# Weight abs-mean loads moved from the sync queue to the scalar queue, with the abs-mean, second-half x and last weight-quantisation schedules respaced

A Trainium2 kernel in raw Bass for eight cores, reviewed for correctness before it was run.

## The reference

~~~python
import numpy as np
import jax
import jax.numpy as jnp
def _softmax(x, axis=-1):
    return jax.nn.softmax(x, axis=axis)
def _gelu(x):
    return jax.nn.gelu(x, approximate=True)
def _silu(x):
    return jax.nn.silu(x)
def _sigmoid(x):
    return jax.nn.sigmoid(x)
def _layernorm(x, axis=-1, eps=1e-5):
    m = jnp.mean(x, axis=axis, keepdims=True)
    v = jnp.var(x, axis=axis, keepdims=True)
    return (x - m) / jnp.sqrt(v + eps)
def _scatter_add(tgt, idx, src, axis=0):
    return tgt.at[idx].add(src)
def _segment_sum(src, seg, n):
    return jax.ops.segment_sum(src, seg, n)
kernel_name = 'mk_recurrent_d1_jaxref_2048_cbf732'
def setup_inputs(seed: int = 0):
    np.random.seed(seed)
    _w = jnp.asarray
    def _L0_attn_setup():
        import jax, jax.numpy as jnp
        import numpy as np
        D_MODEL = 2048
        NHEAD = 16
        LN_EPS = 1e-05
        key = jax.random.key(seed)
        ks = jax.random.split(key, 6)
        scale = 1.0 / np.sqrt(D_MODEL)
        return {'x': jax.random.normal(ks[0], (4, 4096, D_MODEL), dtype=jnp.float32), 'Wq': jax.random.normal(ks[1], (D_MODEL, D_MODEL), dtype=jnp.float32) * scale, 'Wv': jax.random.normal(ks[2], (D_MODEL, D_MODEL), dtype=jnp.float32) * scale, 'Wg': jax.random.normal(ks[3], (D_MODEL, D_MODEL), dtype=jnp.float32) * scale, 'Wo': jax.random.normal(ks[4], (D_MODEL, D_MODEL), dtype=jnp.float32) * scale, 'beta': jnp.full((NHEAD,), -0.2, dtype=jnp.float32), 'ln_g': jnp.ones((D_MODEL,), dtype=jnp.float32), 'ln_b': jnp.zeros((D_MODEL,), dtype=jnp.float32)}
    _L0_attn_in = _L0_attn_setup()
    def _L0_ffn_setup():
        import jax, jax.numpy as jnp
        import numpy as np
        DIM = 2048
        INNER = 4 * DIM
        EPS = 1e-05
        def simple_rms_norm(x):
            d = x.shape[-1]
            n = jnp.linalg.norm(x, axis=-1, keepdims=True)
            return x / jnp.maximum(n, 1e-12) * jnp.sqrt(jnp.asarray(d, x.dtype))
        def activation_quant(x):
            scale = 127.0 / jnp.clip(jnp.max(jnp.abs(x), axis=-1, keepdims=True), EPS)
            return jnp.clip(jnp.round(x * scale), -128, 127) / scale
        def weight_quant(w):
            scale = 1.0 / jnp.clip(jnp.mean(jnp.abs(w)), EPS)
            return jnp.clip(jnp.round(w * scale), -1, 1) / scale
        def ste(x, q):
            return x + jax.lax.stop_gradient(q - x)
        def bitlinear158(x, w):
            xn = simple_rms_norm(x)
            xq = ste(xn, activation_quant(xn))
            wq = ste(w, weight_quant(w))
            return jnp.einsum('bsi,oi->bso', xq, wq)
        key = jax.random.key(seed)
        k1, k2, k3 = jax.random.split(key, 3)
        x = jax.random.normal(k1, (4, 2048, DIM), dtype=jnp.float32)
        w1 = jax.random.normal(k2, (INNER, DIM), dtype=jnp.float32) * DIM ** (-0.5)
        w2 = jax.random.normal(k3, (DIM, INNER), dtype=jnp.float32) * INNER ** (-0.5)
        return {'x': x, 'w1': w1, 'w2': w2}
    _L0_ffn_in = _L0_ffn_setup()
    _d = {
        "L0_attn_x": _L0_attn_in["x"],
        "L0_attn_Wq": _L0_attn_in["Wq"],
        "L0_attn_Wv": _L0_attn_in["Wv"],
        "L0_attn_Wg": _L0_attn_in["Wg"],
        "L0_attn_Wo": _L0_attn_in["Wo"],
        "L0_attn_beta": _L0_attn_in["beta"],
        "L0_attn_ln_g": _L0_attn_in["ln_g"],
        "L0_attn_ln_b": _L0_attn_in["ln_b"],
        "L0_ffn_w1": _L0_ffn_in["w1"],
        "L0_ffn_w2": _L0_ffn_in["w2"],
    }
    _x0 = _d["L0_attn_x"]
    _d["L0_attn_x"] = jax.random.normal(jax.random.fold_in(jax.random.key(seed), 1), (2, 16384, 2048), dtype=_x0.dtype)
    del _x0
    return _d
def reference(L0_attn_x, L0_attn_Wq, L0_attn_Wv, L0_attn_Wg, L0_attn_Wo, L0_attn_beta, L0_attn_ln_g, L0_attn_ln_b, L0_ffn_w1, L0_ffn_w2):
    def _L0_attn_ref(x, Wq, Wv, Wg, Wo, beta, ln_g, ln_b):
        import jax, jax.numpy as jnp
        import numpy as np
        D_MODEL = 2048
        NHEAD = 16
        LN_EPS = 1e-05
        B, S, D = x.shape
        H = NHEAD
        Dh = D // H
        q = (x @ Wq).reshape(B, S, H, Dh)
        v = (x @ Wv).reshape(B, S, H, Dh)
        lam = jax.nn.sigmoid(beta)[None, :, None]
        v_t = jnp.moveaxis(v, 1, 0)
        def step(prev, vt):
            new = lam * prev + vt
            return (new, new)
        _, rest = jax.lax.scan(step, v_t[0], v_t[1:])
        states = jnp.concatenate([v_t[:1], rest], axis=0)
        states = jnp.moveaxis(states, 0, 1)
        y = (q * states).reshape(B, S, D)
        mu = jnp.mean(y, axis=-1, keepdims=True)
        var = jnp.var(y, axis=-1, keepdims=True)
        y = (y - mu) * jax.lax.rsqrt(var + LN_EPS) * ln_g + ln_b
        gate = jax.nn.silu(x @ Wg)
        y = y * gate
        return y @ Wo
    def _L0_ffn_ref(x, w1, w2):
        import jax, jax.numpy as jnp
        import numpy as np
        DIM = 2048
        INNER = 4 * DIM
        EPS = 1e-05
        def simple_rms_norm(x):
            d = x.shape[-1]
            n = jnp.linalg.norm(x, axis=-1, keepdims=True)
            return x / jnp.maximum(n, 1e-12) * jnp.sqrt(jnp.asarray(d, x.dtype))
        def activation_quant(x):
            scale = 127.0 / jnp.clip(jnp.max(jnp.abs(x), axis=-1, keepdims=True), EPS)
            return jnp.clip(jnp.round(x * scale), -128, 127) / scale
        def weight_quant(w):
            scale = 1.0 / jnp.clip(jnp.mean(jnp.abs(w)), EPS)
            return jnp.clip(jnp.round(w * scale), -1, 1) / scale
        def ste(x, q):
            return x + jax.lax.stop_gradient(q - x)
        def bitlinear158(x, w):
            xn = simple_rms_norm(x)
            xq = ste(xn, activation_quant(xn))
            wq = ste(w, weight_quant(w))
            return jnp.einsum('bsi,oi->bso', xq, wq)
        h = jax.nn.gelu(bitlinear158(x, w1), approximate=False)
        h = jax.nn.gelu(h, approximate=False)
        return bitlinear158(h, w2)
    x = L0_attn_x
    xn = _layernorm(x, axis=-1)
    s = _L0_attn_ref(xn, L0_attn_Wq, L0_attn_Wv, L0_attn_Wg, L0_attn_Wo, L0_attn_beta, L0_attn_ln_g, L0_attn_ln_b)
    g = _silu(_L0_ffn_ref(xn, L0_ffn_w1, L0_ffn_w2))
    x = x + s * g
    return x
~~~

## The kernel before

This version passed the check below.

Parts that the change does not touch are left out, as marked.

~~~python
import numpy as np
import ml_dtypes
import concourse.bass as bass
import concourse.mybir as mybir
from concourse.bass_utils import run_bass_kernel_spmd
from contextlib import ExitStack
F32 = mybir.dt.float32
BF16 = mybir.dt.bfloat16
FP8 = mybir.dt.float8e4
I32 = mybir.dt.int32
AF = mybir.ActivationFunctionType
ALU = mybir.AluOpType
AX = mybir.AxisListType
D = 2048
INNER = 8192
NCORE = 8
TOK = 4096
PREF = 12288
NPT = PREF // 128
NT = 512
LN_EPS = 1e-5
SQD = 45.254833995939045
SQI = 90.50966799187809
Q, GV, GG, GO = 0, 1, 2, 3
ABS_SHARE = {0: 24, 1: 90, 2: 100, 3: 42}
QUANT_SHARE = {0: 36, 1: 20, 2: 20, 3: 32, 4: 20}
EARLY = 8
NE = EARLY // 2
SPLIT = 5
EARLY_AT = (0, 4, 10)
HR = 64 + EARLY
class Tally:
    def __init__(self, sem, table):
        self.sem, self.n, self.table = sem, 0, table
    def up(self, *name, k=1):
        self.n += k
        if name:
            self.table[name] = self.n
        return k
    def mark(self, *name):
        self.table[name] = self.n
    def at(self, *name):
        return self.table.get(name, 1)
def share(total, s, steps=64):
    return range(total * s // steps, total * (s + 1) // steps)
ABS_BASE = {0: 0, 1: 24, 2: 114, 3: 214}
QUANT_BASE = {0: 0, 1: 36, 2: 56, 3: 76, 4: 108}
def abs_share(st, s):
    if st == 0:
        return [ABS_BASE[0] + g for g in share(ABS_SHARE[0], s - 48, 16)] if s >= 48 else []
    return [ABS_BASE[st] + g for g in share(ABS_SHARE[st], s)]
PREF_HOME = [0, 1, 2, 3, 0, 1, 2, 3, 0, 1, 2, 4, 0, 1, 2, 4, 0, 1, 4, 0, 1, 4, 0, 1]
def slot_step(k):
    return 16 + (k - 12) * 30 // 12
def slot_at(s):
    return [k for k in range(12, 25) if slot_step(k) == s]
def home_before(g):
    old = [i for i in range(g) if PREF_HOME[i] == PREF_HOME[g]]
    return old[-1] if old else -1
def o0_step(i):
    return 5 + i * 58 // 63
def o0_chunks(s):
    return [divmod(i + 64, 16) for i in range(64) if o0_step(i) == s]
def quant_steps(st, s):
    if st == Q:
        return share(QUANT_SHARE[Q], s, 56) if s < 56 else []
    return share(QUANT_SHARE[st], s)
def ring_attn(hf, st, c):
    return 64 * hf + 16 * st + c
def ring_up(b, k):
    if b == 0:
        return 128 + k
    if k >= NE:
        return 192 + 88 * (b - 1) + k
    return 160 + k if b == 1 else 224 + 88 * (b - 2) + k
def ring_down(b, r):
    if b == 0:
        return 160 + NE + r
    return 224 + 88 * (b - 1) + (NE if b < 7 else 0) + r
PASSES = ("M2", "M5", "M4", "M3", "M1", "M6", "M7")
COMBO = {"M2": 0, "M5": 1, "M1": 2, "M6": 3, "M7": 4}
T_PAIR = {2: ((1, 0), (0, 0), -1), 3: ((0, 1), (1, 1), -1), 4: ((0, 0), (1, 1), 1),
          5: ((0, 0), (0, 1), 1), 6: ((1, 0), (1, 1), 1)}
W_PAIR = ((2, 3, 1), (0, 1, 1), (0, 3, 1), (2, 0, -1), (1, 3, -1))
QUADRANT = ((1, 0), (0, 1), (1, 1), (0, 0))
# ... lines 86 to 90 left out
QUADS = ((0,), (1, 2), (3, 4), (5,))
# ... lines 92 to 112 left out
def _program(nc, tables):
    def dt(name, shape, dtyp, kind):
        return nc.dram_tensor(name, shape, dtyp, kind=kind).ap()
# ... lines 116 to 132 left out
    with ExitStack() as ctx:
# ... lines 134 to 137 left out
        OX, OY, ORING, OZ = 0, 65536, 131072, 147456
        OXT, OROW, OMACC, OBG, OQST, OP, OSM = 163840, 172032, 176128, 178176, 194560, 198656, 206848
# ... lines 140 to 149 left out
        macc = [at("macc0", 512, F32, OMACC), at("macc1", 512, F32, OP + 4096)]
        bg = [at(f"bg{i}", 1024, F32, OBG + 4096 * i) for i in range(4)]
        bgi = [at(f"bgi{i}", 1024, I32, OBG + 4096 * i) for i in range(4)]
        pf = [[at(f"pf{h}{j}", 2048, BF16, home + 4096 * j) for j in range(4)]
# ... lines 154 to 205 left out
        MEAN = small("MEAN", 32)
        VAR = small("VAR", 32)
        RS = small("RS", 32)
        AQ = small("AQ", 32)
# ... lines 210 to 222 left out
        BASE = [small(f"BASE{i}", 64, BF16) for i in range(2)]
# ... lines 224 to 228 left out
        ps = [ctx.enter_context(nc.psum_tensor(f"ps{i}", [128, 512], F32)) for i in range(8)]
        def tally(name):
            return Tally(ctx.enter_context(nc.semaphore(name)), tables.setdefault(name, {}))
        T = tally("t_done")
        V = tally("v_done")
        S = tally("s_done")
        CL = tally("consts_loaded")
        XS = [tally(f"x_loaded{i}") for i in range(4)]
        XT = [tally(f"xt_loaded{i}") for i in range(4)]
        XP = [tally(f"xq_loaded{i}") for i in range(4)]
        P = tally("p_done")
        PF = [[tally(f"pref_loaded{h}{j}") for j in range(4)] for h in range(5)]
        BG = [tally(f"bg_loaded{i}") for i in range(4)]
        RG = [tally(f"ring_loaded{i}") for i in range(4)]
        RF = [tally(f"wq_loaded{i}") for i in range(4)]
        QS = [tally(f"quant_stored{i}") for i in range(2)]
        SS = [tally(f"s_stored{i}") for i in range(2)]
        XR = [tally(f"res_loaded{i}") for i in range(4)]
        SI = [tally(f"s_loaded{i}") for i in range(4)]
        OS = [tally(f"out_stored{i}") for i in range(4)]
        CI = [tally(f"quad_loaded{i}") for i in range(4)]
        CS = [tally(f"combo_stored{i}") for i in range(4)]
# ... lines 251 to 269 left out
        def e2_half(th):
            return e2b[:, 256 * th:256 * th + 256].rearrange("p (o t) -> p o t", o=1).broadcast_to([128, 2, 256])
        def bg_src(g):
            i, hh = g // 2, g % 2
            if i < 64:
# ... lines 275 to 288 left out
        def sync(b):
            def load_x(n, m):
                i = 4 * n + m
                if n == 4 and m < 2:
                    b.wait_ge(V.sem, V.at("yg", 0, 63))
                elif i >= 4:
                    b.wait_ge(V.sem, V.at("xst", i - 4 if i < 6 else i - 2))
                r = 512 * n + 128 * m
                k = xs_at(i)
                b.dma_start(out=xs[k][:, :], in_=x_d[r:r + 128, :]).then_inc(XS[k].sem, XS[k].up("x", i, k=16))
            def load_xt(n, c):
                i = 16 * n + c
                if i >= 4:
                    b.wait_ge(P.sem, P.at("xn", i - 4))
                    b.wait_ge(S.sem, S.at("xsq", i - 4))
                b.dma_start(out=xt[i % 4][:, :], in_=xT_d[n, c]).then_inc(XT[i % 4].sem, XT[i % 4].up("xt", i, k=16))
            def load_xq(blk, c):
                i = 128 + 16 * blk + c
                if i < 132:
                    b.wait_ge(P.sem, P.at("xn", i - 4))
                else:
                    b.wait_ge(V.sem, V.at("xqi", i - 4))
                b.wait_ge(S.sem, S.at("xq", i - 4) if i >= 132 else S.at("xsq", i - 4))
                b.dma_start(out=xt[i % 4][:, :], in_=xT_d[blk, c]).then_inc(XT[i % 4].sem, XT[i % 4].up("xt", i, k=16))
            def load_bg(g, k):
                if g < 4:
                    b.wait_ge(T.sem, T.at("pz", 22))
                elif g < 260:
                    b.wait_ge(S.sem, S.at("abs", g - 4))
                else:
                    b.wait_ge(V.sem, V.at("qf", g - 4))
                b.dma_start(out=bg[g % 4][:, :], in_=bg_src(k)).then_inc(BG[g % 4].sem, BG[g % 4].up("bg", g, k=16))
            def store_quant(j):
                b.wait_ge(V.sem, V.at("quant", j))
                b.dma_start(out=quant_dst(j), in_=qst[j % 2][:, :]).then_inc(QS[j % 2].sem, QS[j % 2].up("q", j, k=16))
            def load_pair(j):
                if j >= 2:
                    store_quant(j - 2)
                for hh in range(2):
                    load_bg(256 + 2 * j + hh, 2 * j + hh)
            for m in range(4):
                load_x(0, m)
            for dst, src in ((ident, ident_i), (iota, iota_i), (beta, beta_i), (lng, lng_i), (lnb, lnb_i)):
                b.dma_start(out=dst[:, :], in_=src).then_inc(CL.sem, CL.up(k=16))
            b.dma_start(out=id16[0:16, :], in_=id16_i).then_inc(CL.sem, CL.up("all", k=16))
            for n in range(4):
                for c in range(16):
                    load_xt(n, c)
                    if n < 3 and c in (1, 2, 5, 8):
                        load_x(n + 1, (1, 2, 5, 8).index(c))
            for s in range(48, 64):
                for g in abs_share(0, s):
                    load_bg(g, g)
            for st in (GV, GG, GO):
                for s in range(64):
                    for g in abs_share(st, s):
                        load_bg(g, g)
                    if st == GO:
                        if s < 4:
                            load_x(4, s)
                            load_xt(4, s)
                        for n, c in o0_chunks(s):
                            if (n, c) < (7, 12):
                                load_xt(n + (c + 4) // 16, (c + 4) % 16)
                            if n < 7 and c in (1, 2, 5, 8):
                                load_x(n + 1, (1, 2, 5, 8).index(c))
            for st in range(4):
                for s in range(64):
                    for j in quant_steps(st, s):
                        load_pair(QUANT_BASE[st] + j)
                    if st == GO and s % 2 == 1:
                        load_xq(s // 32, (s // 2) % 16)
            b.wait_ge(QS[0].sem, QS[0].at("q", 62))
            b.wait_ge(QS[1].sem, QS[1].at("q", 63))
            def load_ring(r, src):
                b.wait_ge(T.sem, T.at("blk", r - 4))
                b.dma_start(out=wf[r % 4][:, :], in_=src).then_inc(RF[r % 4].sem, RF[r % 4].up("w", r, k=16))
            for blk in range(8):
                for k in range(0 if blk == 0 else NE, 32):
                    load_ring(ring_up(blk, k), wq1_d[k])
                    if blk == 0 and k >= 3:
                        for j in share(QUANT_SHARE[4], k - 3, 32):
                            load_pair(QUANT_BASE[4] + j)
                if blk == 0:
                    for k in range(29, 32):
                        for j in share(QUANT_SHARE[4], k, 32):
                            load_pair(QUANT_BASE[4] + j)
                    store_quant(126)
                    store_quant(127)
                if blk < 7:
                    for k in range(NE):
                        load_ring(ring_up(blk + 1, k), wq1_d[k])
                if blk == 0:
                    for i in range(2):
                        b.wait_ge(QS[i].sem, QS[i].at("q", 126 + i))
                if blk == 0:
                    for r in range(32):
                        load_ring(ring_down(0, r), wq2_d[r])
                for r in range(56 if blk else 0):
                    m, qd = PASSES[r // 8], r % 8
                    if m in COMBO:
                        if blk == 1:
                            i = (5 * qd + COMBO[m]) % 4
                            b.wait_ge(CS[i].sem, CS[i].at("c", qd, COMBO[m]))
                        load_ring(ring_down(blk, r), wqs_d[COMBO[m], qd])
                    else:
                        load_ring(ring_down(blk, r), wq2_d[quad_tile(qd, 3 if m == "M4" else 0)])
            for i in range(4):
                b.wait_ge(OS[i].sem, OS[i].at("o", 7, 12 + i))
        def pool(b):
# ... lines 399 to 403 left out
            def load_pref(g):
                old = home_before(g)
                if old >= 0:
                    b.wait_ge(T.sem, T.at("pz", old))
                elif PREF_HOME[g] == 4:
                    b.wait_ge(V.sem, V.at("xst", 15))
                for i in range(4 * g, 4 * g + 4):
                    t, sem = pref(i)
                    b.dma_start(out=t[:, :], in_=xp_d[128 * i:128 * i + 128, :]).then_inc(sem.sem, sem.up("p", i, k=16))
            def x_norm(n, c):
                i = 16 * n + c
                b.wait_ge(V.sem, V.at("xc", i))
                if n >= 4 and c == 0:
                    b.wait_ge(T.sem, T.at("mm", 0, GG, 60 + n - 4))
                b.tensor_tensor(xn_at(c, n % 4), xt[i % 4][:, :], rsb[:, :], ALU.mult).then_inc(P.sem, P.up("xn", i))
            def add_sum(hf, s):
# ... lines 420 to 451 left out
            for r in range(16, 19):
                load_w(0, GV, r - 16)
            for k in range(16, 128):
                if k + 3 < 128:
                    load_w((k + 3) // 64, (k + 3) // 16 % 4, (k + 3) % 16)
                hf, st, c = k // 64, k // 16 % 4, k % 16
                if st == GV:
                    for s in range(4 * c, 4 * c + 4):
                        add_sum(hf, s)
                        if c > 0:
                            add_square(hf, s)
                if st == GO:
                    if hf == 0:
                        for s in range(4 * c, 4 * c + 4):
                            for xnn, xc in o0_chunks(s):
                                x_norm(xnn, xc)
                    b.wait_ge(S.sem, S.at("ev", hf, GO, 4 * c + 3))
                    b.dma_start(out=s_d[hf, c], in_=sst[c % 2][:, :]
                                ).then_inc(SS[c % 2].sem, SS[c % 2].up("s", hf, c, k=16))
# ... lines 471 to 561 left out
        def vector(b):
# ... lines 563 to 685 left out
            def pref_part(k, q):
                if q == 0:
                    if k > 0:
                        pref_var(k - 1)
                    if k < 24:
                        pref_expc(k)
                elif q == 1:
                    if k > 0:
                        pref_bias(k - 1)
                    if k < 24:
                        pref_stats(k, 0)
                elif q == 3 and k < 24:
                    pref_stats(k, 1)
            def q_rows(blk, banks):
# ... lines 700 to 703 left out
            def q_chunk(blk, c):
                i = 128 + 16 * blk + c
                X = XT[i % 4] if blk < 2 else XP[i % 4]
# ... lines 707 to 749 left out
            def quant_pair(j):
# ... lines 751 to 757 left out
                V.mark("quant", j)
            def quant_share(st, s, n=64):
                for j in (quant_steps(st, s) if n == 64 else share(QUANT_SHARE[st], s, n)):
                    quant_pair(QUANT_BASE[st] + j)
            for hf in range(2):
                if hf == 1:
                    b.wait_ge(S.sem, S.at("abs", 255))
                    own()
                    b.reduce_sum(wcol[:, 0:1], absw[:, 0:128], AX.X).then_inc(V.sem, V.up())
# ... lines 767 to 773 left out
                    for s in range(64):
                        if s == 0:
                            x_final(7, 5)
                            own()
                            b.tensor_scalar(E1[:, :], E1[:, :], wcol[:, 2:3], None, ALU.mult).then_inc(V.sem, V.up("e1"))
                        quant_share(Q, s)
                for s, (c, n) in enumerate(steps(hf, GV)):
                    if hf == 0 and n == 0:
                        b.wait_ge(T.sem, T.at("carry", c))
                        own()
                        b.tensor_copy(carry[:, c:c + 1], ps[4][:, c:c + 1]).then_inc(V.sem, V.up("carry", c))
                    b.wait_ge(T.sem, T.at("mm", hf, GV, s))
                    b.wait_ge(S.sem, S.at("ev", hf, Q, 63))
                    if hf == 1 and s < 2:
# ... lines 788 to 796 left out
                    if hf == 1:
                        quant_share(GV, s)
                for n in range(4):
                    b.wait_ge(T.sem, T.at("ymean", hf, n))
# ... lines 801 to 813 left out
                def gated(s):
                    c1, n1 = divmod(s, 4)
                    b.wait_ge(S.sem, S.at("ev", hf, GG, s))
                    b.wait_ge(V.sem, V.at("nrm2", hf, s))
                    b.scalar_tensor_tensor(y_at(c1, n1), nrmt[s % 2][:, :], lnb[:, c1:c1 + 1], gate[s % 4][:, :],
                                           ALU.add, ALU.mult).then_inc(V.sem, V.up("yg", hf, s))
                for s, (c, n) in enumerate(steps(hf, GG)):
                    own()
                    b.tensor_tensor(nrmt[s % 2][:, :], y_at(c, n), tok(sumy, n), ALU.subtract
# ... lines 823 to 830 left out
                    if hf == 1:
                        quant_share(GG, s)
                gated(63)
                for s in range(64):
# ... lines 835 to 845 left out
                    else:
                        if s in (3, 36):
                            q_rows(s // 32, (5, 6, 7))
                        if s % 2 == 1 and s > 3:
                            k = (s - 5) // 2
                            q_chunk(k // 16, k % 16)
                        quant_share(GO, s)
            for k in (30, 31):
                q_chunk(1, k % 16)
# ... lines 855 to 863 left out
            def up_stats(blk, ic):
# ... lines 865 to 873 left out
                if blk > 0 and ic == 0:
                    b.tensor_copy(hsum[p][:, :], hsq[i % 2][:, :]).then_inc(V.sem, V.up("acc", blk, ic))
                elif blk > 0:
                    b.tensor_tensor(hsum[p][:, :], hsum[p][:, :], hsq[i % 2][:, :], ALU.add
                                    ).then_inc(V.sem, V.up("acc", blk, ic))
# ... lines 879 to 888 left out
            def combo(qd, piece):
# ... lines 890 to 896 left out
                if q == 0:
                    if 5 * qd + i >= 4:
                        b.wait_ge(CS[k].sem, CS[k].at("c", (5 * qd + i - 4) // 5, (5 * qd + i - 4) % 5))
                    elif qd + i == 0:
                        for h in range(2):
                            b.wait_ge(QS[h].sem, QS[h].at("q", 126 + h))
# ... lines 903 to 971 left out
                t_ops(blk, 5, 0, 16)
                b.wait_ge(T.sem, T.at("pass", blk, 4))
                for i in range(4):
                    b.tensor_tensor(part(d, i), part(d, i), ps[i][:, :], ALU.add).then_inc(V.sem, V.up())
                    b.tensor_tensor(part(c11, i), part(c11, i), ps[i][:, :], ALU.add).then_inc(V.sem, V.up("m1", blk))
                t_ops(blk, 5, 16, 32)
                t_ops(blk, 6, 0, 16)
                b.wait_ge(T.sem, T.at("pass", blk, 5))
                for i in range(4):
                    out_unit(blk, 8 + i, ps[4 + i][:, :], part(d, i))
                t_ops(blk, 6, 16, 32)
                b.wait_ge(T.sem, T.at("pass", blk, 6))
                for i in range(4):
                    out_unit(blk, 12 + i, ps[i][:, :], part(c11, i))
                V.mark("c11", blk)
            for blk in range(8):
                for ic in range(EARLY if blk else 0, 64):
                    up_scale(blk, ic)
                    if ic >= (EARLY + 2 if blk else 2):
                        up_stats(blk, ic - 2)
                    if blk == 0 and ic % 2 == 1:
                        quant_share(4, ic // 2, 32)
                    if blk == 1:
                        qd, pieces = combo_at(ic)
                        for piece in pieces:
                            combo(qd, piece)
                    if 1 <= blk < 7:
                        if ic == q_row_step(blk) + 1:
                            q_rows(blk + 1, (4, 5, 6) if blk == 1 else (0, 1, 2))
                        for k in range(16):
                            if q_step(blk, k) == ic:
                                q_chunk(blk + 1, k)
                up_stats(blk, 62)
                up_stats(blk, 63)
                if blk < 7:
                    up_scale(blk + 1, 0)
                    up_scale(blk + 1, 1)
                b.wait_ge(T.sem, T.at("hfin", blk))
                own()
                b.reduce_max(fh[:, 0:4], ps[0][:, :].rearrange("p (m f) -> p m f", m=4), AX.X).then_inc(V.sem, V.up())
                b.tensor_copy(fh[:, 4:8], ps[1][:, 0:4]).then_inc(V.sem, V.up())
                own()
# ... lines 1014 to 1060 left out
        def scalar(b):
# ... lines 1062 to 1107 left out
            def pref_part(k, q):
                if q == 0 and k > 0:
                    pref_ln(k - 1)
                elif q == 1 and k > 0:
                    pref_base(k - 1)
                if k < 24:
                    pref_pass(k, q)
            def evac(hf, st, s, c, n, bank):
                b.wait_ge(T.sem, T.at("mm", hf, st, s))
                if st == Q:
                    if hf == 1 and s == 0:
                        b.wait_ge(T.sem, T.at("mm", 0, GO, 63))
                    b.activation(y_at(c, n), ps[bank][:, :], AF.Copy).then_inc(S.sem, S.up("ev", hf, st, s))
                elif st == GG:
                    if s >= 4:
                        b.wait_ge(V.sem, V.at("yg", hf, s - 4))
                    elif s == 0:
                        b.wait_ge(V.sem, V.at("kept", hf, 15))
                    b.activation(gate[s % 4][:, :], ps[bank][:, :], AF.Silu).then_inc(S.sem, S.up("ev", hf, st, s))
                else:
                    if n == 0 and c >= 2:
                        b.wait_ge(SS[c % 2].sem, SS[c % 2].at("s", hf, c - 2))
                    elif n == 0:
                        b.wait_ge(V.sem, V.at("yg", hf, 63))
                    b.activation(sst[c % 2][:, 512 * n:512 * n + 512], ps[bank][:, :], AF.Copy
                                 ).then_inc(S.sem, S.up("ev", hf, st, s))
            def absmean(st, s):
                for g in abs_share(st, s):
                    b.wait_ge(BG[g % 4].sem, BG[g % 4].at("bg", g))
                    b.activation(bg[g % 4][:, :], bg[g % 4][:, :], AF.Abs, accum_out=absw[:, g:g + 1]
                                 ).then_inc(S.sem, S.up("abs", g))
            def quant_scale(st, s, n=64):
                for j in (quant_steps(st, s) if n == 64 else share(QUANT_SHARE[st], s, n)):
                    j += QUANT_BASE[st]
                    for g in (256 + 2 * j, 257 + 2 * j):
                        b.wait_ge(BG[g % 4].sem, BG[g % 4].at("bg", g))
                        if g == 256:
                            b.wait_ge(V.sem, V.at("wscale"))
                        b.activation(bgi[g % 4][:, :], bg[g % 4][:, :], AF.Copy,
                                     scale=wcol[:, 4:5] if j < 64 else wcol[:, 5:6]).then_inc(S.sem, S.up("qs", g))
            order = q0_steps()
            x_rs(0)
            for n in range(4):
                for c in range(16):
                    x_sq(n, c)
                    if c < 15 and c % 5 < 4:
                        pref_part(3 * n + c // 5, c % 5)
                    if n > 0 and c in (2, 4, 6, 8):
                        s = 4 * (n - 1) + (2, 4, 6, 8).index(c)
# ... lines 1157 to 1184 left out
            def q_conv(blk, c):
                i = 128 + 16 * blk + c
                b.wait_ge(V.sem, V.at("xqi", i))
                if blk < 2 and c == 0:
                    b.wait_ge(T.sem, T.at("mm", 1, GG, 63))
                b.activation(xq[blk % 2][:, 512 * c:512 * c + 512], xti[i % 4][:, :], AF.Copy
                             ).then_inc(S.sem, S.up("xq", i))
            for hf in range(2):
                if hf == 1:
                    for s, (c, n) in enumerate(steps(1, Q)):
# ... lines 1195 to 1197 left out
                        if s >= 2:
                            quant_scale(Q, s - 2)
                for s, (c, n) in enumerate(steps(hf, GV)):
                    b.wait_ge(V.sem, V.at("y", hf, s))
                    if s >= 6:
# ... lines 1203 to 1208 left out
                        b.activation(sqt[s % 2][:, :], y_at(c, n), AF.Square).then_inc(S.sem, S.up("ysq", hf, s))
                    if hf == 0:
                        absmean(GV, s)
                    else:
                        quant_scale(GV, s)
                for s, (c, n) in enumerate(steps(hf, GG)):
                    evac(hf, GG, s, c, n, s % 4)
                    if s == 3:
                        for k in range(4):
                            b.wait_ge(V.sem, V.at("yvar", hf, k))
                            b.activation(tok(sumq, k), tok(sumq, k), AF.Ln, bias=eps).then_inc(S.sem, S.up())
                            own()
                            b.activation(tok(sumq, k), tok(sumq, k), AF.Exp, scale=-0.5).then_inc(S.sem, S.up("yrs", hf, k))
                    if hf == 0:
                        absmean(GG, s)
                    else:
                        quant_scale(GG, s)
                for s, (c, n) in enumerate(steps(hf, GO)):
                    evac(hf, GO, s, c, n, s % 4)
                    if hf == 0:
                        if s == 4:
                            x_rs(4)
                        for xnn, xc in o0_chunks(s):
                            x_sq(xnn, xc)
                            if xnn > 4 and xc == 3:
                                x_nrm(xnn - 1)
                            if xnn < 7 and xc == 11:
                                x_rs(xnn + 1)
                        absmean(GO, s)
                    else:
                        if s % 2 == 1 and s > 3:
                            k = (s - 5) // 2
                            q_conv(k // 16, k % 16)
                        quant_scale(GO, s)
            for k in (30, 31):
                q_conv(1, k % 16)
            def square(blk, ic):
                i = 64 * blk + ic
                b.wait_ge(S.sem, S.at("h", i))
                if i >= 2:
                    b.wait_ge(V.sem, V.at("acc", (i - 2) // 64, (i - 2) % 64))
                    if i < 66:
                        b.wait_ge(P.sem, P.at("hsum", i - 2))
                b.activation(hsq[i % 2][:, :], h_at(blk, ic), AF.Square).then_inc(S.sem, S.up("hsq", i))
            def up_act(blk, ic):
                i = 64 * blk + ic
                b.wait_ge(V.sem, V.at("u", blk, ic))
                if i >= 2:
                    b.wait_ge(S.sem, S.at("h", i - 2))
                b.activation(g1[i % 2][:, :], ut[i % 2][:, :], AF.Gelu).then_inc(S.sem, S.up("g1", i))
                if ic > 0 and not (blk and ic == EARLY):
                    square(blk, ic - 1)
                b.wait_ge(S.sem, S.at("g1", i))
                b.activation(h_at(blk, ic), g1[i % 2][:, :], AF.Gelu).then_inc(S.sem, S.up("h", i))
                if ic == 63:
                    square(blk, ic)
            for blk in range(8):
                for ic in range(EARLY if blk else 0, 64):
                    up_act(blk, ic)
                    if blk == 0 and ic % 2 == 1:
                        quant_scale(4, ic // 2, 32)
                    if 1 <= blk < 7:
                        for k in range(16):
                            if q_step(blk, k) == ic:
                                q_conv(blk + 1, k)
                if blk < 7:
                    up_act(blk + 1, 0)
                    up_act(blk + 1, 1)
                b.wait_ge(V.sem, V.at("hn2", blk))
                b.activation(fh[:, 8:16], fh[:, 0:8], AF.Sqrt).then_inc(S.sem, S.up("hnrm", blk))
                if blk < 7:
                    for ic in range(2, SPLIT):
                        up_act(blk + 1, ic)
                for n in range(128 if blk else 64):
                    if blk < 7 and n in EARLY_AT:
                        up_act(blk + 1, SPLIT + EARLY_AT.index(n))
                    for p, at_n, dst in ((0, 90, m2), (1, 122, m5)):
                        if n == at_n:
                            b.wait_ge(T.sem, T.at("pass", blk, p))
                            for i in range(4):
                                b.activation(dst[blk % 2][:, 512 * i:512 * i + 512], ps[4 * p + i][:, :], AF.Copy
# ... lines 1290 to 1311 left out
        def tensor(b):
# ... lines 1313 to 1340 left out
            def project(hf, st, s, c, n, bank):
                r = ring_attn(hf, st, c)
                src = y_at if st == GO else xn_at
                b.wait_ge(RG[r % 4].sem, RG[r % 4].at("w", r))
                for dc in range(16):
# ... lines 1346 to 1390 left out
            for hf in range(2):
                if hf == 1:
                    for s, (c, n) in enumerate(steps(1, Q)):
                        if s == 1:
# ... lines 1395 to 1397 left out
                            x_maxes(7, 5)
                        b.wait_ge(S.sem, S.at("ev", 1, Q, s - 4) if s >= 4 else S.at("ev", 0, GO, 60 + s))
                        b.wait_ge(P.sem, P.at("xn", 16 * (4 + n) + 15))
                        project(1, Q, s, c, n, s % 4)
                for s, (c, n) in enumerate(steps(hf, GV)):
                    r = ring_attn(hf, GV, c)
                    if s >= 4:
                        b.wait_ge(V.sem, V.at("scan", hf, s - 4))
# ... lines 1406 to 1408 left out
                    if hf == 0 and n == 0:
# ... lines 1410 to 1415 left out
                        mm.then_inc(T.sem, T.up("carry", c))
                    project(hf, GV, s, c, n, s % 4)
                for s, (c, n) in enumerate(steps(hf, GG)):
                    if s >= 4:
                        b.wait_ge(S.sem, S.at("ev", hf, GG, s - 4))
                    else:
                        b.wait_ge(V.sem, V.at("scan", hf, 60 + s))
                    project(hf, GG, s, c, n, s % 4)
                    if s == 2:
                        for k in range(4):
                            b.wait_ge(P.sem, P.at("sumy", hf, 60 + k))
                            b.matmul(ps[4 + k][:, :], ones[:, :], tok(sumy, k), start=True, stop=True
                                     ).then_inc(T.sem, T.up("ymean", hf, k))
                    if s == 3:
                        for k in range(4):
                            b.wait_ge(P.sem, P.at("sumq", hf, 60 + k))
                            b.wait_ge(V.sem, V.at("ymean", hf, k))
                            b.matmul(ps[4 + k][:, :], ones[:, :], tok(sumq, k), start=True, stop=True
                                     ).then_inc(T.sem, T.up("ymsq", hf, k))
                for s, (c, n) in enumerate(steps(hf, GO)):
                    if hf == 0:
                        if s == 5:
                            x_rows(4, (6, 7))
                        for xnn, xc in o0_chunks(s):
                            if xnn > 4 and xc == 0:
                                x_maxes(xnn - 1, 5)
                            if xnn < 7 and xc == 15:
                                x_rows(xnn + 1, (6, 7))
                    elif s in (2, 34):
                        q_rows(s // 32, (5, 6, 7))
                    b.wait_ge(S.sem, S.at("ev", hf, GO, s - 4) if s >= 4 else S.at("ev", hf, GG, 60 + s))
                    if c == 0:
                        b.wait_ge(V.sem, V.at("yg", hf, 60 + n))
                    project(hf, GO, s, c, n, s % 4)
            def up(blk, ic):
                r = ring_up(blk, ic // 2)
                bank = up_bank(blk, ic)
                if ic >= EARLY + 4 or 4 <= ic < EARLY:
                    b.wait_ge(V.sem, V.at("u", blk, ic - 4))
                elif ic >= EARLY and blk == 0:
                    b.wait_ge(S.sem, S.at("ev", 1, GO, 60 + ic - EARLY))
                elif ic >= EARLY and blk == 1:
                    b.wait_ge(V.sem, V.at("v", 0, 8 + ic - EARLY))
                elif ic >= EARLY:
                    b.wait_ge(V.sem, V.at("sum", blk - 1, 8 + ic - EARLY))
                elif blk == 0:
                    b.wait_ge(V.sem, V.at("qrow", 1, 2))
                elif blk == 1:
                    b.wait_ge(V.sem, V.at("u", 0, EARLY - 4 + ic))
                elif blk == 2:
                    b.wait_ge(V.sem, V.at("qrow", 2, 2))
                else:
# ... lines 1468 to 1478 left out
            def down_fast(blk):
                for p in range(7):
                    if p == 0:
                        b.wait_ge(V.sem, V.at("e2", blk))
                    elif p == 1 and blk < 7:
                        b.wait_ge(V.sem, V.at("u", blk + 1, EARLY - 1))
                    elif p == 2:
                        b.wait_ge(S.sem, S.at("m2", blk))
                    elif p == 3:
                        b.wait_ge(S.sem, S.at("m5", blk))
                    elif p == 4:
                        b.wait_ge(V.sem, V.at("c21", blk))
                    elif p == 5:
                        b.wait_ge(V.sem, V.at("c12", blk))
                    elif p == 6:
                        b.wait_ge(V.sem, V.at("m1", blk))
                    for qd in range(8):
# ... lines 1496 to 1498 left out
                        for kc in range(8 * a, 8 * a + 8):
                            if p == 0:
                                src = h_at(blk, kc)[:, 0:256]
                            elif p == 1:
                                src = h_at(blk, 32 + kc)[:, 256:512]
                            else:
                                src = t_at(32 * (p - 2) + kc)
                            if pz == 0 and p < 2:
                                b.wait_ge(S.sem, S.at("hq", blk, 32 * p + kc))
                            elif pz == 0:
                                b.wait_ge(V.sem, V.at("t", blk, p, kc))
                            for j in range(4):
# ... lines 1511 to 1516 left out
            for blk in range(8):
# ... lines 1518 to 1549 left out
                for pz in range(0 if blk else 4):
                    if pz == 0:
                        b.wait_ge(V.sem, V.at("e2", 0))
                    elif pz == 1:
                        b.wait_ge(V.sem, V.at("u", 1, EARLY - 1))
                    else:
# ... lines 1556 to 1585 left out
def _blocks(W):
    K, M = W.shape
# ... lines 1588 to 1622 left out
~~~

## The change

The 256 weight tiles read for the mean of absolute values are now loaded by the scalar engine, which also consumes them, three tiles ahead of use. That leaves the sync queue free to fetch the second half of x without queuing behind those loads. The abs-mean work shifts out of the output projection into the value and gate projections, and the second-half normalisation starts four steps later. The last 20 quantisation pairs are packed into the first 26 weight steps of the up projection, so they finish earlier.

~~~diff
--- before.py
+++ after.py
@@ -21,9 +21,9 @@
 LN_EPS = 1e-5
 SQD = 45.254833995939045
 SQI = 90.50966799187809
 Q, GV, GG, GO = 0, 1, 2, 3
-ABS_SHARE = {0: 24, 1: 90, 2: 100, 3: 42}
+ABS_SHARE = {0: 24, 1: 96, 2: 106, 3: 30}
 QUANT_SHARE = {0: 36, 1: 20, 2: 20, 3: 32, 4: 20}
 EARLY = 8
 NE = EARLY // 2
 SPLIT = 5
@@ -42,9 +42,9 @@
     def at(self, *name):
         return self.table.get(name, 1)
 def share(total, s, steps=64):
     return range(total * s // steps, total * (s + 1) // steps)
-ABS_BASE = {0: 0, 1: 24, 2: 114, 3: 214}
+ABS_BASE = {0: 0, 1: 24, 2: 120, 3: 226}
 QUANT_BASE = {0: 0, 1: 36, 2: 56, 3: 76, 4: 108}
 def abs_share(st, s):
     if st == 0:
         return [ABS_BASE[0] + g for g in share(ABS_SHARE[0], s - 48, 16)] if s >= 48 else []
@@ -57,9 +57,9 @@
 def home_before(g):
     old = [i for i in range(g) if PREF_HOME[i] == PREF_HOME[g]]
     return old[-1] if old else -1
 def o0_step(i):
-    return 5 + i * 58 // 63
+    return 9 + i * 54 // 63
 def o0_chunks(s):
     return [divmod(i + 64, 16) for i in range(64) if o0_step(i) == s]
 def quant_steps(st, s):
     if st == Q:
@@ -310,11 +310,9 @@
                     b.wait_ge(V.sem, V.at("xqi", i - 4))
                 b.wait_ge(S.sem, S.at("xq", i - 4) if i >= 132 else S.at("xsq", i - 4))
                 b.dma_start(out=xt[i % 4][:, :], in_=xT_d[blk, c]).then_inc(XT[i % 4].sem, XT[i % 4].up("xt", i, k=16))
             def load_bg(g, k):
-                if g < 4:
-                    b.wait_ge(T.sem, T.at("pz", 22))
-                elif g < 260:
+                if g < 260:
                     b.wait_ge(S.sem, S.at("abs", g - 4))
                 else:
                     b.wait_ge(V.sem, V.at("qf", g - 4))
                 b.dma_start(out=bg[g % 4][:, :], in_=bg_src(k)).then_inc(BG[g % 4].sem, BG[g % 4].up("bg", g, k=16))
@@ -335,15 +333,10 @@
                 for c in range(16):
                     load_xt(n, c)
                     if n < 3 and c in (1, 2, 5, 8):
                         load_x(n + 1, (1, 2, 5, 8).index(c))
-            for s in range(48, 64):
-                for g in abs_share(0, s):
-                    load_bg(g, g)
-            for st in (GV, GG, GO):
+            for st in (GO,):
                 for s in range(64):
-                    for g in abs_share(st, s):
-                        load_bg(g, g)
                     if st == GO:
                         if s < 4:
                             load_x(4, s)
                             load_xt(4, s)
@@ -365,15 +358,12 @@
                 b.dma_start(out=wf[r % 4][:, :], in_=src).then_inc(RF[r % 4].sem, RF[r % 4].up("w", r, k=16))
             for blk in range(8):
                 for k in range(0 if blk == 0 else NE, 32):
                     load_ring(ring_up(blk, k), wq1_d[k])
-                    if blk == 0 and k >= 3:
-                        for j in share(QUANT_SHARE[4], k - 3, 32):
+                    if blk == 0 and 3 <= k < 29:
+                        for j in share(QUANT_SHARE[4], k - 3, 26):
                             load_pair(QUANT_BASE[4] + j)
                 if blk == 0:
-                    for k in range(29, 32):
-                        for j in share(QUANT_SHARE[4], k, 32):
-                            load_pair(QUANT_BASE[4] + j)
                     store_quant(126)
                     store_quant(127)
                 if blk < 7:
                     for k in range(NE):
@@ -988,10 +978,10 @@
                 for ic in range(EARLY if blk else 0, 64):
                     up_scale(blk, ic)
                     if ic >= (EARLY + 2 if blk else 2):
                         up_stats(blk, ic - 2)
-                    if blk == 0 and ic % 2 == 1:
-                        quant_share(4, ic // 2, 32)
+                    if blk == 0 and ic % 2 == 1 and ic < 52:
+                        quant_share(4, ic // 2, 26)
                     if blk == 1:
                         qd, pieces = combo_at(ic)
                         for piece in pieces:
                             combo(qd, piece)
@@ -1130,10 +1120,19 @@
                     elif n == 0:
                         b.wait_ge(V.sem, V.at("yg", hf, 63))
                     b.activation(sst[c % 2][:, 512 * n:512 * n + 512], ps[bank][:, :], AF.Copy
                                  ).then_inc(S.sem, S.up("ev", hf, st, s))
+            def load_abs(g):
+                if g < 4:
+                    b.wait_ge(T.sem, T.at("pz", 22))
+                else:
+                    b.wait_ge(S.sem, S.at("abs", g - 4))
+                b.dma_start(out=bg[g % 4][:, :], in_=bg_src(g)).then_inc(BG[g % 4].sem, BG[g % 4].up("bg", g, k=16))
             def absmean(st, s):
                 for g in abs_share(st, s):
+                    if g + 3 < 256:
+                        for k in range(0 if g == 0 else g + 3, g + 4):
+                            load_abs(k)
                     b.wait_ge(BG[g % 4].sem, BG[g % 4].at("bg", g))
                     b.activation(bg[g % 4][:, :], bg[g % 4][:, :], AF.Abs, accum_out=absw[:, g:g + 1]
                                  ).then_inc(S.sem, S.up("abs", g))
             def quant_scale(st, s, n=64):
@@ -1225,9 +1224,9 @@
                         quant_scale(GG, s)
                 for s, (c, n) in enumerate(steps(hf, GO)):
                     evac(hf, GO, s, c, n, s % 4)
                     if hf == 0:
-                        if s == 4:
+                        if s == 8:
                             x_rs(4)
                         for xnn, xc in o0_chunks(s):
                             x_sq(xnn, xc)
                             if xnn > 4 and xc == 3:
@@ -1264,10 +1263,10 @@
                     square(blk, ic)
             for blk in range(8):
                 for ic in range(EARLY if blk else 0, 64):
                     up_act(blk, ic)
-                    if blk == 0 and ic % 2 == 1:
-                        quant_scale(4, ic // 2, 32)
+                    if blk == 0 and ic % 2 == 1 and ic < 52:
+                        quant_scale(4, ic // 2, 26)
                     if 1 <= blk < 7:
                         for k in range(16):
                             if q_step(blk, k) == ic:
                                 q_conv(blk + 1, k)
@@ -1433,9 +1432,9 @@
                             b.matmul(ps[4 + k][:, :], ones[:, :], tok(sumq, k), start=True, stop=True
                                      ).then_inc(T.sem, T.up("ymsq", hf, k))
                 for s, (c, n) in enumerate(steps(hf, GO)):
                     if hf == 0:
-                        if s == 5:
+                        if s == 9:
                             x_rows(4, (6, 7))
                         for xnn, xc in o0_chunks(s):
                             if xnn > 4 and xc == 0:
                                 x_maxes(xnn - 1, 5)
~~~

## The check

The check is the build for the chip, then a run in the instruction-level simulator with its race detector on. The run must end, and the outputs must be finite and agree with the reference within bounds. The ways it can end:

A. it passes
B. a data race: two accesses to the same memory (SBUF, PSUM or DRAM) that nothing orders, a PSUM bank conflict among them
C. a semaphore race: a wait that different increments can meet, or an increment or clear that is not ordered with a wait and can change what the wait sees
D. deadlock or hang: instructions wait on each other for ever, whether the build finds the cycle, the simulator stops, or the run times out
E. NaN or inf turns up in an output or on the way
F. wrong values: finite, but they differ from the reference by more than the check allows
G. a read of memory that was never written or still holds another tile's data, or an access out of bounds
H. the build refuses the kernel: no space, an operand or instruction that the hardware rules do not allow, or a check of the builder such as low-precision accumulation
I. the chip stops the program with an error

## The review, before the run

**Shares.** 24+96+106+30 = 256, and the bases 0, 24, 120, 226 match, so `absw` still gets every column once. `load_abs` covers 0..3 at g=0, then g+3 up to 255 at g=252. Each tile is loaded exactly once.

**bg buffers.** A load of g overwrites `bg[g % 4]` only after `S.at("abs", g - 4)`, whose activation was issued earlier on the same engine. The first four loads keep the `T.at("pz", 22)` wait that protects the aliased prefix tiles. The old first `absmean` depended on `pz` 22 through its load, so no new cycle comes from that wait. Sync's first quant loads (256..259) wait for abs 252..255. Safe.

**x loads on sync.** The abs waits no longer pace them. `load_x(4, 0)` still waits for `V.at("yg", 0, 63)` ahead of everything else in that loop. `load_xt` waits for `xn` and `xsq` of i-4, and later x loads wait for `xst`. No ordering appears to have rested on the removed waits.

**o0 schedule.** `9 + i * 54 // 63` runs from 9 to 63 and places all 64 chunks.
- Two chunks share a step at (0,1), (7,8), (14,15) and so on. None crosses a 16-chunk boundary.
- `x_rs(4)` at scalar step 8 precedes `x_rows(4)` at tensor step 9.
- For block 5, `x_rs` falls at step 18, `x_rows` at 21, the first chunk at 22.
- Pool at c=5 may block on chunk 16. It has already issued weights through c=8, so tensor can reach step 21. Safe.
- The vector lines for this stage are not shown, but vector gates no projection step between 5 and 8.

**Last quant share.** `share(20, s, 26)` for s=0..25 covers 20 pairs on sync (k=3..28), scalar and vector (odd ic up to 51). A store of j-2 waits for vector work at least two shares back, and ring loads through k are already issued. No cycle. `store_quant(126)` and `store_quant(127)` still close the list.

**BG counts: least trust.** Every BG semaphore now has two issuers. `Tally.up` does `self.n += k` and records `self.table[name] = self.n`, so recorded values follow the order in which the engine functions are built, not execution order. Previously sync issued all BG loads, 0..255 then 256..511, so both orders agreed. Now sync issues only `load_bg(256 + 2 * j + hh, ...)`, and scalar issues 0..255 from `load_abs`.

The functions are defined in the order sync, pool, vector, scalar, tensor. The calls themselves are in lines left out, and the change does not touch them. If they follow definition order, sync's 256 loads count first, 64 per semaphore:
- ("bg", 256) is recorded as 16, and BG[0] ends at n = 1024.
- Scalar's g=0 load is then recorded as 1040, and g=4 as 1056.

At run time scalar issues loads 0..3, which raise each BG semaphore by 16. It then executes `b.wait_ge(BG[g % 4].sem, BG[g % 4].at("bg", g))` for g=0, needing 1040. The other 1024 would have to come from sync's quant loads. The first of those waits for abs 252, which scalar can only produce after passing this wait. Scalar stops around step 48 of the first Q stage, and every engine waiting on its evacuations stops behind it. A second build pass reproduces the same numbers.

Other loads split between queues have a semaphore set per issuer: XT with XP, and RG with RF. BG was not split. If scalar were built before sync, the counts would be 16..1024 and then 1040 onward. Load 256 is ordered behind abs 252, so that case has neither a semaphore race nor a deadlock. The forecast therefore rests on the build order, and definition order is the likelier one.

**Numerics.** The same tiles feed the same accumulations, and values are unchanged if the kernel ends.

Chances: A 0.37, B 0.04, C 0.05, D 0.48, E 0.01, F 0.02, G 0.01, H 0.02, I 0.00.

Forecast: D

## The result

The version deadlocked.

~~~text
DeadlockException: Deadlock detected!
simulate(): machine quiescent with 5 timeline(s) still parked — deadlock:
  core 0 I-22442: parked on SemWait { wait: SyncWait { sync_type: semaphore, id: 137, ant_name: Some("bg_loaded0"), wait_mode: sem_ge_imm, wait_value: Some(1040), wait_reg: None }, receive_overhead_ns: 4 }
  core 0 I-3205: parked on SemWait { wait: SyncWait { sync_type: semaphore, id: 100, ant_name: Some("t_done"), wait_mode: sem_ge_imm, wait_value: Some(164), wait_reg: None }, receive_overhead_ns: 8 }
  core 0 I-33670: parked on SemWait { wait: SyncWait { sync_type: semaphore, id: 102, ant_name: Some("s_done"), wait_mode: sem_ge_imm, wait_value: Some(345), wait_reg: None }, receive_overhead_ns: 12 }
  core 0 I-432: parked on SemWait { wait: SyncWait { sync_type: semaphore, id: 101, ant_name: Some("v_done"), wait_mode: sem_ge_imm, wait_value: Some(1132), wait_reg: None }, receive_overhead_ns: 0 }
  core 0 I-7897: parked on SemWait { wait: SyncWait { sync_type: semaphore, id: 100, ant_name: Some("t_done"), wait_mode: sem_ge_imm, wait_value: Some(173), wait_reg: None }, receive_overhead_ns: 11 }
  Core 0: DVE waits for PE, PE waits for ACT, ACT waits for SP, SP waits for DVE.
  Core 0: DVE is stuck at I-7897 (EventSemaphore, just before kernel.py:739): t_done (Sem100) is 161 and must be >= 173. PE I-33687 (Matmult, kernel.py:1345) would add 1, but comes 17 instructions after I-33670, where PE is stuck; 1488 more instructions would add to it.
  Core 0: PE is stuck at I-33670 (EventSemaphore, just before kernel.py:1345): s_done (Sem102) is 343 and must be >= 345. ACT I-22443 (Activation, kernel.py:1136) would add 1, but comes 1 instruction after I-22442, where ACT is stuck; 3882 more instructions would add to it.
  Core 0: ACT is stuck at I-22442 (EventSemaphore, just before kernel.py:1136): bg_loaded0 (Sem137) is 16 and must be >= 1040. SP I-657 (DMACopy, kernel.py:318) would add 16, but comes 225 instructions after I-432, where SP is stuck; 126 more instructions would add to it.
  Core 0: SP is stuck at I-432 (EventSemaphore, just before kernel.py:298): v_done (Sem101) is 763 and must be >= 1132. DVE I-7898 (TensorCopy, kernel.py:739) would add 1, but comes 1 instruction after I-7897, where DVE is stuck; 5745 more instructions would add to it.
  Core 0: PL is stuck at I-3205 (EventSemaphore, just before kernel.py:393): t_done (Sem100) is 161 and must be >= 164. PE I-33687 (Matmult, kernel.py:1345) would add 1, but comes 17 instructions after I-33670, where PE is stuck; 1488 more instructions would add to it.
~~~

## The repair

A later version passed the same check. Against the failing version:

~~~diff
--- before.py
+++ after.py
@@ -232,18 +232,19 @@
         T = tally("t_done")
         V = tally("v_done")
         S = tally("s_done")
         CL = tally("consts_loaded")
         XS = [tally(f"x_loaded{i}") for i in range(4)]
         XT = [tally(f"xt_loaded{i}") for i in range(4)]
         XP = [tally(f"xq_loaded{i}") for i in range(4)]
         P = tally("p_done")
         PF = [[tally(f"pref_loaded{h}{j}") for j in range(4)] for h in range(5)]
+        BA = [tally(f"abs_loaded{i}") for i in range(4)]
         BG = [tally(f"bg_loaded{i}") for i in range(4)]
         RG = [tally(f"ring_loaded{i}") for i in range(4)]
         RF = [tally(f"wq_loaded{i}") for i in range(4)]
         QS = [tally(f"quant_stored{i}") for i in range(2)]
         SS = [tally(f"s_stored{i}") for i in range(2)]
         XR = [tally(f"res_loaded{i}") for i in range(4)]
         SI = [tally(f"s_loaded{i}") for i in range(4)]
         OS = [tally(f"out_stored{i}") for i in range(4)]
         CI = [tally(f"quad_loaded{i}") for i in range(4)]
@@ -1120,25 +1121,25 @@
                     elif n == 0:
                         b.wait_ge(V.sem, V.at("yg", hf, 63))
                     b.activation(sst[c % 2][:, 512 * n:512 * n + 512], ps[bank][:, :], AF.Copy
                                  ).then_inc(S.sem, S.up("ev", hf, st, s))
             def load_abs(g):
                 if g < 4:
                     b.wait_ge(T.sem, T.at("pz", 22))
                 else:
                     b.wait_ge(S.sem, S.at("abs", g - 4))
-                b.dma_start(out=bg[g % 4][:, :], in_=bg_src(g)).then_inc(BG[g % 4].sem, BG[g % 4].up("bg", g, k=16))
+                b.dma_start(out=bg[g % 4][:, :], in_=bg_src(g)).then_inc(BA[g % 4].sem, BA[g % 4].up("bg", g, k=16))
             def absmean(st, s):
                 for g in abs_share(st, s):
                     if g + 3 < 256:
                         for k in range(0 if g == 0 else g + 3, g + 4):
                             load_abs(k)
-                    b.wait_ge(BG[g % 4].sem, BG[g % 4].at("bg", g))
+                    b.wait_ge(BA[g % 4].sem, BA[g % 4].at("bg", g))
                     b.activation(bg[g % 4][:, :], bg[g % 4][:, :], AF.Abs, accum_out=absw[:, g:g + 1]
                                  ).then_inc(S.sem, S.up("abs", g))
             def quant_scale(st, s, n=64):
                 for j in (quant_steps(st, s) if n == 64 else share(QUANT_SHARE[st], s, n)):
                     j += QUANT_BASE[st]
                     for g in (256 + 2 * j, 257 + 2 * j):
                         b.wait_ge(BG[g % 4].sem, BG[g % 4].at("bg", g))
                         if g == 256:
                             b.wait_ge(V.sem, V.at("wscale"))
~~~

## Which parts matter

Each of these was run through the same check:

- only the part of the repair at lines 241 to 241 (from `BG = [tally(f"bg_loaded{i}") for i in range(4)]`) of the failing version: deadlocked, as before
- the repair without its part at lines 1129 to 1129 (from `b.dma_start(out=bg[g % 4][:, :], in_=bg_src(g)).then_inc(BG[g % 4].sem`) of the failing version: deadlocked, as before
- the repair without its part at lines 1135 to 1135 (from `b.wait_ge(BG[g % 4].sem, BG[g % 4].at("bg", g))`) of the failing version: deadlocked, as before

## Why

**The lines.** `load_abs`, new on the scalar queue, ends in `.then_inc(BG[g % 4].sem, BG[g % 4].up("bg", g, k=16))`. Sync's `load_bg` raises the same four semaphores. `Tally.up` does `self.n += k` and `self.table[name] = self.n`, so each value is fixed in the order the engine functions are built, whatever order the loads run in.

**The arithmetic.** Sync now issues only tiles 256 to 511. That is 64 loads on `BG[0]`, or 64 × 16 = 1024. Scalar's load of g = 0 is recorded next, as 1024 + 16 = 1040. The tool shows exactly this wait: `bg_loaded0 (Sem137) is 16 and must be >= 1040`. The 16 is scalar's own load of tile 0, already landed. The 1040 also shows that all of sync's loads were counted before scalar's first.

The tool reports SP I-657 and 126 more instructions that would add to it. That is 127, or 64 sync loads and 63 further scalar loads.

**Code order.**
- On scalar, the wait for tile 0 precedes its Abs activation (line 1136) and every later load and evacuation.
- On sync, `load_x(4, 0)` in the `GO` loop precedes every `load_bg`. From its wait to the end of that loop there are 4 × 5 + 60 × 3 + 12 × 2 = 224 instructions, then one wait, then the first `load_bg` DMA. That is 225 on, as the tool says of I-657 after I-432. So I-432 is the wait on `V.at("yg", 0, 63)`.
- On vector, the `yg` products of half 0 come after the point where vector is parked.

**The cycle.** Scalar waits for sync's quantisation loads. Sync waits for vector's `yg`, vector waits for tensor (`t_done` 161 of 173), and tensor waits for scalar (`s_done` 343 of 345). Pool is parked on `t_done` and is not in the cycle. Had sync passed I-432, its wait before load 256 would still need `S.at("abs", 252)`, which scalar cannot reach.

**The repair.** It adds four semaphores, `BA`. `load_abs` raises them and `absmean` waits on them. `BA` now has scalar as its only issuer and `BG` has sync, so recorded and executed orders agree. Tile 0 is recorded as 16 on `BA[0]`, and tile 256 as 16 on `BG[0]`. This is a cure, since each wait now names the load it is meant for.

The runs show that the changes at lines 1129 and 1135 are both needed; leaving out the declaration alone was not run, but both lines use the name it defines.
- The declaration alone deadlocks, because nothing uses it.
- Without line 1129, `absmean` waits on a `BA` semaphore that nothing raises; the missing table entry gives a wait of 1.
- Without line 1135, it waits for 1 on a `BG` that only sync raises, and sync's first such load still waits for abs 252.

The last two explanations are read from the code, as no messages are printed for those runs.

The new shares and bases, `o0_step`, the shifts of `x_rs(4)` and `x_rows(4)`, and the 26-step packing stay unchanged in the passing version. They are not the cause.

**Not settled.** The names behind `t_done` 173 and `s_done` 345 are in lines left out. Lowering scalar's waits on the shared `BG` by hand would not be enough: `("bg", 256)` would still be recorded as 16, a count that scalar's own tile-0 load already meets (not run).

## On a chip

Yes, it would hang there too: the semaphore, its increments and the wait of 1040 belong to the program, and no timing lets sync's loads come first. The Trainium skill's page on debugging hangs lists an unsatisfiable set of semaphore waits as a cause of hangs at the kernel level. No chip run is shown.

## The review in hindsight

The forecast was right, and the step that decided it was the note that "recorded values follow the order in which the engine functions are built, not execution order". It then derived 1040 for tile 0, which is the value in the tool message.

One detail differed. The review had sync held at its first quantisation load, since "The first of those waits for abs 252". Sync in fact stopped 224 instructions before that load's wait, at `load_x(4, 0)` on `V.at("yg", 0, 63)`. The review had quoted that wait among the x loads but did not carry it into the cycle. Both waits close it, so the verdict is unaffected.

The large chance left for A rested on the calling order of the engine functions, which is in lines left out. The review named that as the open point and chose definition order; the 1040 confirms that sync was built before scalar.

## What to carry to other kernels

When a DMA stream moves to another engine's queue, list every issuer that raises its semaphore. If wait values come from a counter that runs while the program is built, two issuers on one semaphore are numbered in build order, and a wait can demand increments that only come later at run time. Give each issuer its own semaphores, one per buffer slot as `BA` and `BG` have here, and move the increment and the wait together: the runs above deadlocked with either half missing.
